# A change to a kernel

A Trainium2 kernel in raw Bass. Each change is traced through the code before it is run; then its result is given, and at the end why.

## The inputs

From the reference program:

~~~python
kernel_name = 'mk_flamingo_gated_d2_seqx_r8_112fb4'
~~~

The reference program's inputs, by name, type and shape:

~~~text
x: float32 [64, 64, 128]
ctx_1024: float32 [64, 64, 128]
g_xattn: float32 [2]
g_ffn: float32 [2]
L0_xattn_wq: float32 [128, 128]
L0_xattn_wk: float32 [128, 128]
L0_xattn_wv: float32 [128, 128]
L0_xattn_wo_w: float32 [128, 128]
L0_xattn_wo_b: float32 [128]
L0_ffn_gate_w: float32 [64, 128]
L0_ffn_gate_bias: float32 [64]
L0_ffn_Wg: float32 [64, 88, 128]
L0_ffn_Wu: float32 [64, 88, 128]
L0_ffn_Wd: float32 [64, 128, 88]
L0_ffn_Sg: float32 [176, 128]
L0_ffn_Su: float32 [176, 128]
L0_ffn_Sd: float32 [128, 176]
L1_xattn_W_q: float32 [128, 128]
L1_xattn_b_q: float32 [128]
L1_xattn_W_k: float32 [128, 128]
L1_xattn_b_k: float32 [128]
L1_xattn_W_v: float32 [128, 128]
L1_xattn_b_v: float32 [128]
L1_xattn_W_o: float32 [128, 128]
L1_xattn_b_o: float32 [128]
L1_ffn_Wg: float32 [128, 8]
L1_ffn_W1: float32 [8, 128, 512]
L1_ffn_b1: float32 [8, 512]
L1_ffn_W2: float32 [8, 512, 128]
L1_ffn_b2: float32 [8, 128]
~~~

## The kernel

This version passes the check below. Parts that the changes do not touch are left out, as marked.

~~~python
import numpy as np
from contextlib import ExitStack
import concourse.bass as bass
from concourse import mybir
ALU = mybir.AluOpType
ACT = mybir.ActivationFunctionType
AX = mybir.AxisListType
F32 = mybir.dt.float32
F32R = mybir.dt.float32r
BF16 = mybir.dt.bfloat16
P = 128
BATCH, SEQ, D = 64, 64, 128
TOK = BATCH * SEQ
HEADS, HD = 16, 8
EPS = 1e-5
MASKED = -1e30
# ... lines 17 to 22 stand in the diff
SHARED = 176
RSCALE = 2.5
ROUTED0 = E0 * I0
ROWS0 = ROUTED0 + SHARED
E1, F1 = 8, 512
# ... lines 28 to 30 left out
C_ID, C_ID2, C_VM, C_JM, C_HM, C_COS, C_SIN, C_BAND, C_TRI, C_END = (
# ... lines 32 to 56 left out
def build(nc, A, out):
    x_dram = A["x"].rearrange("b s d -> (b s) d").rearrange("(t p) d -> p t d", p=P)
    out_dram = out.rearrange("b s d -> (b s) d").rearrange("(t p) d -> p t d", p=P)
    with ExitStack() as ctx:
        def sb(name, shape, dt=F32):
            return ctx.enter_context(nc.sbuf_tensor(name, shape, dt))
        def sem(name):
            return ctx.enter_context(nc.semaphore(name))
        bank = [ctx.enter_context(nc.psum_tensor(f"bank{i}", [P, 512], F32)) for i in range(8)]
        score = bank[0:4]
        w0, w1, w2, w3 = bank[4:8]
        x = sb("x", [P, TOK])
        xn2T = sb("xn2T", [P, TOK])
        rwT = sb("rwT", [P, TOK], F32R)
        cst = sb("cst", [P, C_END])
# ... lines 72 to 79 left out
        mhalf = sb("mhalf", [P, 2])
        idle = sb("idle", [P, 48])
        wq = sb("wq", [P, 2, 2 * P])
        wv = sb("wv", [P, P])
# ... lines 84 to 86 left out
        bcol = sb("bcol", [P, 2])
        bq4 = sb("bq4", [P, 4])
# ... lines 89 to 91 left out
        bvm = sb("bvm", [P, P])
        ctxT = sb("ctxT", [P, 2, GB, 2, SEQ])
        st = sb("st", [P, 2, 2, 6])
        mv = sb("mv", [P, 2, 2, 2])
        ve = sb("ve", [P, 2, 2])
        rs = sb("rs", [P, 2, 2])
        xn = sb("xn", [P, 2, 2, P])
        xnT = sb("xnT", [P, 2, GTOK])
        rope = sb("rope", [P, 4, GTOK])
        qr = sb("qr", [P, GTOK])
        qm = sb("qm", [P, 2, GB, 4, SEQ])
        kr = sb("kr", [P, 2, GTOK])
        vm = sb("vm", [P, 2, GB, STRIPS, VW])
        nmax = sb("nmax", [P, 4, 8], F32R)
        work = sb("work", [P, 4, 512])
        work2 = sb("work2", [P, 3, 512])
        rden = sb("rden", [P, 2, GB, 2])
        rdm = sb("rdm", [P, 2, GB, 2, 2])
        on = sb("on", [P, 2, GB, P])
# ... lines 111 to 119 stand in the diff
        sc = sb("sc", [P, 2 * E0])
        choice = sb("choice", [P, 2 * E0])
# ... lines 122 to 145 left out
            S["ctx"] = [sem(f"ctx_loaded{L}_{i}") for i in range(2)]
# ... lines 147 to 151 left out
        def first(value, n):
            return isinstance(value, int) and value == n
        held = {}
        def hold(eng, semaphore, value):
            eng.wait_ge(semaphore, value)
            if not isinstance(value, int):
                n = held.setdefault((eng.engine, semaphore.name), len(held))
                if eng.engine == mybir.EngineType.Pool:
                    eng.tensor_tensor(idle[:, n:n + 1], mhalf[:, 0:1], mhalf[:, 1:2], ALU.add)
# ... lines 161 to 176 stand in the diff
            S = layers[0]
            def small(L, S):
                pre = f"L{L}_"
                sp.dma_start(gates[:, 0:2], A["g_xattn"].rearrange("(a n) -> a n", a=1).to_broadcast([P, 2])).then_inc(S["weights"], 16)
                sp.dma_start(gates[:, 2:4], A["g_ffn"].rearrange("(a n) -> a n", a=1).to_broadcast([P, 2])).then_inc(S["weights"], 16)
                for n, s in enumerate(("q", "k")):
                    src = A[pre + "w" + s]
                    sp.dma_start(wq[:, n, 0:src.shape[1]], src).then_inc(S["weights"], 16)
                sp.dma_start(wv[:], A[pre + "wv"]).then_inc(S["weights"], 16)
                sp.dma_start(wo[:], A[pre + "wo"]).then_inc(S["weights"], 16)
# ... lines 187 to 217 left out
        def _(pe):
            ident = cst[:, C_ID:C_ID + P]
            def attention(L):
                S = layers[L]
                pe.wait_ge(s_setup, 3)
# ... lines 223 to 243 stand in the diff
                                           start=False, stop=False, skip_group_check=True)
                        mm.then_inc(S["scores"], 1)
                    def shift(u):
                        pe.wait_ge(S["max_done"], M * 4 + (u + 1))
# ... lines 248 to 305 stand in the diff
                            mm = pe.matmul(w[:, h * GTOK:(h + 1) * GTOK], wq[:, n, h * P:(h + 1) * P], rhs,
# ... lines 307 to 382 stand in the diff
                chunks = (46, 32)[L]
                routed = (44, 32)[L]
                pe.wait_ge(s_ffw, (4 * 16, 9 * 16)[L])
                pe.wait_ge(s_sel, 16 * (L + 1))
                pe.wait_ge(S["x2_kept"], GROUPS)
                pe.wait_ge(S["rt_copied"], GROUPS)
                pe.wait_ge(S["x2t_copied"], GROUPS)
                pe.wait_ge(S["o_done"], GROUPS * 4)
                with pe.Fori(0, FGROUPS) as g:
# ... lines 392 to 395 left out
                    def down(c):
                        rows = SHARED // 2 if (L == 0 and c >= routed) else P
# ... lines 398 to 427 left out
                    for t in range(4):
                        mm = pe.transpose(bank[7][:, t * P:(t + 1) * P], ysb[:, t * P:(t + 1) * P], cst[:, C_ID:C_ID + P])
                    mm.then_inc(S["yt"], 1)
# ... lines 431 to 435 left out
        def _(act):
            for L in range(2):
                S = layers[L]
# ... lines 439 to 513 stand in the diff
                with act.Fori(0, FGROUPS) as g:
                    for c in range(chunks):
                        rows = SHARED // 2 if (L == 0 and c >= routed) else P
# ... lines 517 to 519 left out
                        if L == 0:
                            act.activation(work[0:rows, c % 2, :], bank[c % 2][0:rows, :], ACT.Silu).then_inc(S["act"], 1)
                        else:
                            act.activation(work[:, c % 2, :], bank[c % 2][:, :], ACT.Gelu_apprx_tanh,
                                           bias=b1[:, c:c + 1]).then_inc(S["act"], 1)
# ... lines 525 to 527 left out
        def _(dve):
# ... lines 529 to 531 left out
            dve.tensor_copy(band[:], cst[:, C_BAND:C_BAND + 64]).then_inc(s_setup, 1)
            dve.wait_ge(s_x, 64)
            dve.tensor_copy(vm[:, :, :, :, 32:34].rearrange("p a b s c -> p (a b s) c"),
                            cst[:, C_JM:C_JM + 2].unsqueeze(1).to_broadcast([P, 2 * GB * STRIPS, 2])).then_inc(s_ones, 1)
            for L in range(2):
                S = layers[L]
                E = (E0, E1)[L]
                dve.wait_ge(S["tanh"], 1)
                dve.tensor_scalar(gbo[:], brow[:, 0, :], gates[:, L:L + 1], None, ALU.mult)
                if L:
# ... lines 542 to 550 stand in the diff
                        a.then_inc(S["stats"], 1)
                        hold(dve, S["stats"], j + 1)
                        for t in range(2):
                            a = dve.bn_aggr(mv[:, par, t, :], st[:, par, t, :])
                        a.then_inc(S["varp"], 1)
                    def norm_apply():
                        dve.wait_ge(S["rstd"], j * 2 + 2)
                        for t in range(2):
                            a = dve.tensor_scalar(xn[:, par, t, :], x[:, bass.ds(j * GTOK + t * P, P)],
                                                  mv[:, par, t, 0:1], rs[:, par, t:t + 1], ALU.subtract, ALU.mult)
                        a.then_inc(S["xn"], 1)
                    def max_rows(u):
                        dve.wait_ge(S["scores"], M * 4 + (u + 1))
# ... lines 564 to 590 stand in the diff
                                                  cst[:, C_COS + 64 * h:C_COS + 64 * h + 64].unsqueeze(1).to_broadcast([P, GB, 64]),
# ... lines 592 to 600 stand in the diff
                        dve.wait_ge(S["y"], B + 1)
                        dve.wait_ge(S["xb"], B + 1)
                        xs = x[:, bass.ds(B * GTOK, GTOK)]
                        dve.scalar_tensor_tensor(xs, w1[:, 0:GTOK], gates[:, L:L + 1], xb[:, par, :], ALU.mult, ALU.add).then_inc(S["resid"], 1)
                        hold(dve, S["resid"], B + 1)
                        for t in range(2):
                            a = dve.bn_stats(st2[:, t, :], x[:, bass.ds(B * GTOK + t * P, P)])
# ... lines 608 to 638 stand in the diff
                        steps = (10, 5)[L]
                        n = [0]
# ... lines 641 to 664 left out
                        link(dve.scalar_tensor_tensor(wt, wt, (RSCALE, 1.0)[L], wsum[:].unsqueeze(2).to_broadcast([P, 2, E]),
                                                      ALU.mult, ALU.mult))
                        link(dve.tensor_copy(kept, ws))
                        dve.tensor_copy(parts[:, :, 0, :], kept.bitcast(F32).rearrange("p (t e) -> p t e", e=E))
# ... lines 669 to 713 stand in the diff
                dve.wait_ge(S["pt_copied"], GROUPS * 4)
                with dve.Fori(0, FGROUPS) as g:
                    k0 = g * chunks
                    def weigh(c):
# ... lines 718 to 724 left out
                        src = work[:, 2 + c % 2, :] if L == 0 else work[:, c % 2, :]
                        dve.tensor_tensor(work2[:, c % 3, :], src, bank[4 + c % 2][:, :], ALU.mult).then_inc(S["hid"], 1)
                    for c in range(chunks):
                        if L == 0:
                            rows = SHARED // 2 if c >= routed else P
# ... lines 730 to 741 left out
                    dve.scalar_tensor_tensor(xs, bank[7][:, :], gates[:, 2 + L:3 + L], xs, ALU.mult, ALU.add).then_inc(S["x_done"], 1)
                dve.wait_ge(S["x_done"], FGROUPS)
        @block.gpsimd
        def _(pool):
            pool.memset(mhalf[:], -0.5).then_inc(s_half, 1)
            pool.dma_start(sel[:], A["sel0"]).then_inc(s_sel, 16)
            pool.wait_ge(s_half, 1)
            for L in range(2):
                S = layers[L]
# ... lines 751 to 792 stand in the diff
                        vi = val[:, t * 8:t * 8 + 8].unsqueeze(2).to_broadcast([P, 8, 8])
                        gt = cmp[:, 0, t * 64:t * 64 + 64].rearrange("p (i j) -> p i j", j=8)
# ... lines 795 to 806 left out
                def route0(B):
                    n = [0]
                    def link(ins):
                        n[0] += 1
                        ins.then_inc(S["route_p"], 1)
                        hold(pool, S["route_p"], B * 14 + n[0])
                    link(pool.tensor_tensor(gsum[:], gtop[:, :, 0], gtop[:, :, 1], ALU.add))
                    ranks(link, gsum)
                    link(pool.tensor_scalar(rank[:], rank[:], float(TOPG0), None, ALU.is_lt))
                    if not first(B, 0):
                        pool.wait_ge(S["route_v"], B)
                    pool.tensor_tensor(masked[:].rearrange("p (g e) -> p g e", e=8), choice[:].rearrange("p (g e) -> p g e", e=8),
                                       rank[:].unsqueeze(2).to_broadcast([P, 16, 8]), ALU.mult).then_inc(S["p2v"], 1)
                    assert n[0] == 14, n[0]
                def route1(B):
                    n = [0]
                    def link(ins):
                        n[0] += 1
                        ins.then_inc(S["route_p"], 1)
                        hold(pool, S["route_p"], B * 12 + n[0])
                    ranks(link, sg)
                    if not first(B, 0):
                        hold(pool, S["route_v"], B)
                    pool.tensor_scalar(masked[:, 0:16], rank[:], 2.0, None, ALU.is_lt).then_inc(S["p2v"], 1)
                    assert n[0] == 12, n[0]
# ... lines 832 to 835 left out
    I = {k: np.asarray(v) for k, v in inputs.items()}
# ... lines 837 to 867 left out
~~~

## The check

Each version is built for the chip and then run in the instruction-level simulator with its race detector on. The run must end, and the outputs must be finite and agree with the reference within bounds. A version can fail by a data race, a semaphore race, a deadlock, NaN or inf, wrong values, a read of memory that it has not written, or a refusal by the build. The simulator fills memory that was never written with NaN and refuses most reads of bytes that still belong to an earlier tile.

## Change 1, to the kernel above

~~~diff
--- before.py
+++ after.py
@@ -17,6 +17,7 @@
 GB = 4
 GTOK = GB * SEQ
 GROUPS = TOK // GTOK
+LAGS = 8
 STRIPS = 4
 VW = 34
 E0, I0, TOPK0, NG0, TOPG0 = 64, 88, 8, 8, 4
@@ -111,9 +112,9 @@
         aT = sb("aT", [P, GTOK])
         xb = sb("xb", [P, 2, GTOK])
         st2 = sb("st2", [P, 2, 6])
-        mv2 = sb("mv2", [P, 2, 2])
-        ve2 = sb("ve2", [P, 2])
-        rs2 = sb("rs2", [P, 2])
+        mv2 = sb("mv2", [P, 2, 2, 2])
+        ve2 = sb("ve2", [P, 2, 2])
+        rs2 = sb("rs2", [P, 2, 2])
         xn2 = sb("xn2", [P, 2, P])
         ysb = sb("ysb", [P, FTOK])
         sg = sb("sg", [P, 2 * E0])
@@ -161,16 +162,15 @@
                 else:
                     eng.tensor_copy(idle[:, n:n + 1], cst[:, 0:1])
         def slots(eng, step):
-            for j in range(4):
-                step(j, j % 2, True, j >= 1, j >= 2, j >= 3)
-            with eng.Fori(0, (GROUPS - 6) // 2) as i:
+            def has_group(j):
+                return [0 <= j - lag < GROUPS for lag in range(LAGS)]
+            for j in range(LAGS):
+                step(j, j % 2, *has_group(j))
+            with eng.Fori(0, (GROUPS - LAGS) // 2) as i:
                 for h in range(2):
-                    step(i * 2 + 4 + h, h, True, True, True, True)
-            for j in (GROUPS - 2, GROUPS - 1):
-                step(j, j % 2, True, True, True, True)
-            step(GROUPS, 0, False, True, True, True)
-            step(GROUPS + 1, 1, False, False, True, True)
-            step(GROUPS + 2, 0, False, False, False, True)
+                    step(i * 2 + LAGS + h, h, *has_group(LAGS))
+            for j in range(GROUPS, GROUPS + LAGS - 1):
+                step(j, j % 2, *has_group(j))
         @block.sync
         def _(sp):
             sp.dma_start(cst[:], A["cst"]).then_inc(s_const, 16)
@@ -223,21 +223,23 @@
                 pe.wait_ge(S["weights"], N_SMALL[L])
                 if L:
                     pe.wait_ge(layers[0]["x_done"], FGROUPS)
-                def step(j, par, f, m, b, r):
-                    fp, mp = par, 1 - par
-                    M, B, R = j - 1, j - 2, j - 3
+                def step(j, par, n, f, m, v, b, c, r, k):
+                    F, M, V, B, C, K = j - 1, j - 2, j - 3, j - 4, j - 5, j - 7
+                    odd = 1 - par
+                    def peeled(*js):
+                        return isinstance(j, int) and j in js
                     def scores(u):
                         if u == 0:
                             pe.wait_ge(S["k_done"], M + 1)
                             pe.wait_ge(S["q_masked"], M + 1)
-                        if not first(j, 1):
+                        if not first(M, 0):
                             pe.wait_ge(S["probs"], M * 4 + (u - 3))
                         rows = slice(32 * u, 32 * u + 32)
                         for bb in range(GB):
                             for p in range(2):
                                 c = (bb * 2 + p) * SEQ
-                                mm = pe.matmul(score[u][:, c:c + SEQ], qm[rows, mp, bb, 2 * p:2 * p + 2, :],
-                                               kr[rows, mp, bb * SEQ:(bb + 1) * SEQ],
+                                mm = pe.matmul(score[u][:, c:c + SEQ], qm[rows, par, bb, 2 * p:2 * p + 2, :],
+                                               kr[rows, par, bb * SEQ:(bb + 1) * SEQ],
                                                start=(bb == 0 and p == 0), stop=False, skip_group_check=True)
                         if L == 0:
                             mm = pe.matmul(score[u][:, :], idb[:], band[:].unsqueeze(1).to_broadcast([P, 8, 64]),
@@ -248,58 +250,32 @@
                         pe.matmul(score[u][:, :], idr[:], nmax[:, u, :].unsqueeze(2).to_broadcast([P, 8, 64]),
                                   start=False, stop=True, skip_group_check=True).then_inc(S["shifted"], 1)
                     def turn(u):
-                        pe.wait_ge(S["probs"], M * 4 + (u + 1))
-                        w = (w0, w1)[u % 2]
-                        if u == 0:
-                            if f:
-                                pe.wait_ge(S["xt_copied"], j + 1)
-                            else:
-                                pe.wait_ge(S["v_masked"], GROUPS)
-                        if u == 1 and b:
-                            pe.wait_ge(S["resid"], B + 1)
-                        if u == 2:
-                            pe.wait_ge(S["pt_copied"], M * 4 + 1)
-                        if u == 3:
-                            if b:
-                                pe.wait_ge(S["lg_read"], B + 1)
-                            else:
-                                pe.wait_ge(S["pt_copied"], M * 4 + 2)
+                        pe.wait_ge(S["probs"], V * 4 + (u + 1))
+                        w = (w0, w3, w3, w3)[u]
+                        if u == 0 and not (isinstance(j, int) and j - 2 >= GROUPS):
+                            pe.wait_ge(S["k_read"], j - 1)
+                        if u == 1 and k:
+                            pe.wait_ge(S["rt_copied"], K + 1)
                         for bb in range(GB):
                             mm = pe.transpose(w[:, bb * P:(bb + 1) * P], work[:, u, bb * P:(bb + 1) * P], ident)
                         mm.then_inc(S["pt"], 1)
                     def values(u):
-                        pe.wait_ge(S["pt_copied"], M * 4 + (u + 1))
-                        w = (w3, w2)[u % 2]
+                        pe.wait_ge(S["pt_copied"], V * 4 + (u + 1))
+                        w = w2
                         if u == 0:
-                            pe.wait_ge(S["v_done"] if L else S["v_masked"], M + 1)
-                            if r:
-                                pe.wait_ge(S["rt_copied"], R + 1)
-                            elif b:
-                                pe.wait_ge(S["o_done"], M * 4 - 1)
-                            else:
-                                pe.wait_ge(S["k_read"], M + 1)
-                        if u == 1:
-                            if b:
-                                pe.wait_ge(S["x2t_copied"], B + 1)
-                            else:
-                                pe.wait_ge(S["q_read"], j + 1)
-                        if u == 2:
-                            if f:
-                                pe.wait_ge(S["k_read"], j + 1)
-                            else:
-                                pe.wait_ge(S["o_done"], M * 4 + 1)
-                        if u == 3:
-                            pe.wait_ge(S["o_done"], M * 4 + 2)
+                            pe.wait_ge(S["v_done" if L else "v_masked"], V + 1)
+                        if not (u == 0 and first(V, 0)):
+                            pe.wait_ge(S["o_done"], V * 4 + u)
                         for bb in range(GB):
                             mm = pe.matmul(w[:, bb * VW:(bb + 1) * VW], work2[:, u % 2, bb * P:(bb + 1) * P],
-                                           vm[:, mp, bb, u, :], start=True, stop=True)
+                                           vm[:, odd, bb, u, :], start=True, stop=True)
                         mm.then_inc(S["op"], 1)
                     def turn_x():
-                        pe.wait_ge(S["xn"], j + 1)
-                        if not first(j, 0):
-                            pe.wait_ge(S["v_masked"], j)
-                        for t in range(2):
-                            mm = pe.transpose(w0[:, t * P:(t + 1) * P], xn[:, fp, t, :], ident)
+                        pe.wait_ge(S["xn"], F + 1)
+                        if not v and not first(F, 0):
+                            pe.wait_ge(S["k_read"], F)
+                        for t in range(2):
+                            mm = pe.transpose(w0[:, t * P:(t + 1) * P], xn[:, odd, t, :], ident)
                         mm.then_inc(S["xt"], 1)
                     def project(n, w, rhs, done):
                         for h in range(2 - L):
@@ -307,76 +283,82 @@
                                            start=True, stop=True)
                         mm.then_inc(done, 1)
                     def project_q():
-                        if b:
-                            pe.wait_ge(S["at_copied"], B + 1)
-                        elif m:
-                            pe.wait_ge(S["q_read"], j)
-                        pe.wait_ge(S["xt_copied"], j + 1)
-                        project(0, w2, xnT[:, fp, :], S["qp"])
+                        pe.wait_ge(S["xt_copied"], F + 1)
+                        project(0, w0, xnT[:, odd, :], S["qp"])
                     def project_k():
-                        if m:
-                            pe.wait_ge(S["o_done"], M * 4 + 1)
-                        pe.wait_ge(S["ctx"][fp], (j - fp) * 16 + 32)
-                        project(1, w3, ctxT[:, fp, :, 0, :], S["kp"])
+                        pe.wait_ge(S["ctx"][odd], (F - odd) * 16 + 32)
+                        pe.wait_ge(S["q_read"], F + 1)
+                        project(1, w0, ctxT[:, odd, :, 0, :], S["kp"])
                     def project_v():
-                        if m:
-                            pe.wait_ge(S["pt_copied"], M * 4 + 3)
+                        if c:
+                            pe.wait_ge(S["lg_read"], C + 1)
+                        elif b:
+                            pe.wait_ge(S["resid"], B + 1)
+                        elif not first(F, 0):
+                            pe.wait_ge(S["v_masked"], F)
                         for bb in range(GB):
-                            mm = pe.matmul(w0[:, bb * P:(bb + 1) * P], ctxT[:, fp, bb, :, :], wv[:], start=True, stop=True)
+                            mm = pe.matmul(w1[:, bb * P:(bb + 1) * P], ctxT[:, odd, bb, :, :], wv[:], start=True, stop=True)
                         mm.then_inc(S["vp"], 1)
                     def back_attn():
                         pe.wait_ge(S["o_done"], B * 4 + 4)
+                        if peeled(GROUPS + 2, GROUPS + 3):
+                            pe.wait_ge(S["lg_read"], C)
+                        else:
+                            pe.wait_ge(S["v_masked"], j - 1)
                         for bb in range(GB):
-                            mm = pe.matmul(w2[:, bb * SEQ:(bb + 1) * SEQ], on[:, par, bb, :], cst[:, C_ID2:C_ID2 + 64],
+                            mm = pe.matmul(w1[:, bb * SEQ:(bb + 1) * SEQ], on[:, par, bb, :], cst[:, C_ID2:C_ID2 + 64],
                                            start=True, stop=True)
                         mm.then_inc(S["at"], 1)
                     def back_out():
                         pe.wait_ge(S["at_copied"], B + 1)
-                        pe.wait_ge(S["pt_copied"], B * 4 + 4)
                         for t in range(2):
                             mm = pe.matmul(w1[:, t * P:(t + 1) * P], aT[:, t * P:(t + 1) * P], wo[:], start=True, stop=True)
                         mm.then_inc(S["y"], 1)
                     def back_turn():
-                        pe.wait_ge(S["xn2"], B + 1)
-                        if f:
-                            pe.wait_ge(S["q_read"], j + 1)
-                        for t in range(2):
-                            mm = pe.transpose(w2[:, t * P:(t + 1) * P], xn2[:, t, :], ident)
+                        pe.wait_ge(S["xn2"], C + 1)
+                        if b:
+                            pe.wait_ge(S["resid"], B + 1)
+                        else:
+                            pe.wait_ge(S["lg_read"], C)
+                        for t in range(2):
+                            mm = pe.transpose(w1[:, t * P:(t + 1) * P], xn2[:, t, :], ident)
                         mm.then_inc(S["x2t"], 1)
                     def back_logits():
-                        pe.wait_ge(S["x2t_copied"], B + 1)
-                        if m:
-                            pe.wait_ge(S["pt_copied"], M * 4 + 2)
+                        pe.wait_ge(S["x2t_copied"], C + 1)
                         E = (E0, E1)[L]
                         for t in range(2):
                             mm = pe.matmul(w1[:, t * E:(t + 1) * E], ysb[:, t * P:(t + 1) * P], wr[:, 0:E], start=True, stop=True)
                         mm.then_inc(S["lg"], 1)
                     def back_weights():
                         E = (E0, E1)[L]
-                        pe.wait_ge(S["route_v"], R + 1)
-                        if b:
-                            if m:
-                                pe.wait_ge(S["o_done"], M * 4 - 1)
-                            else:
-                                pe.wait_ge(S["o_done"], GROUPS * 4)
+                        pe.wait_ge(S["route_v"], K + 1)
+                        if not v:
+                            pe.wait_ge(S["rt_copied"], K)
                         for t in range(2):
                             mm = pe.transpose(w3[0:2 * E, t * P:(t + 1) * P], rw[:, t * 2 * E:(t + 1) * 2 * E], ident)
                         mm.then_inc(S["rt"], 1)
-                    if m: scores(0); scores(1)
+                    if m: scores(0)
+                    if k: back_weights()
+                    if v: turn(0)
                     if b: back_attn()
+                    if m: scores(1)
+                    if v: values(0); turn(1)
+                    if m: shift(0)
+                    if b: back_out()
                     if f: turn_x()
-                    if m: shift(0); scores(2); shift(1)
-                    if b: back_out()
-                    if r: back_weights()
-                    if m: turn(0); scores(3); shift(2)
+                    if m: scores(2)
+                    if v: values(1); turn(2)
+                    if m: shift(1)
                     if f: project_q()
-                    if m: turn(1); values(0); shift(3)
-                    if b: back_turn()
+                    if c: back_turn()
+                    if m: scores(3)
+                    if v: values(2); turn(3)
+                    if m: shift(2)
                     if f: project_k()
-                    if m: turn(2); values(1)
-                    if b: back_logits()
+                    if c: back_logits()
+                    if v: values(3)
+                    if m: shift(3)
                     if f: project_v()
-                    if m: turn(3); values(2); values(3)
                 slots(pe, step)
             def mixture(L):
                 S = layers[L]
@@ -439,75 +421,79 @@
                 E = (E0, E1)[L]
                 act.wait_ge(S["weights"], N_SMALL[L])
                 act.activation(gates[:], gates[:], ACT.Tanh).then_inc(S["tanh"], 1)
-                def load_ctx(j, par):
-                    src = A["ctxT"][:, bass.ds(j * GTOK, GTOK)].rearrange("d (b s) -> d b s", s=SEQ)
-                    for u in range(2):
-                        act.dma_start(ctxT[:, par, :, u, :], src).then_inc(S["ctx"][par], 16)
                 scale = (HD ** 0.5, HD ** -0.5)[L]
-                def step(j, par, f, m, b, r):
-                    M, B, R = j - 1, j - 2, j - 3
+                def step(j, par, n, f, m, v, b, c, r, k):
+                    F, M, V, B, C, K = j - 1, j - 2, j - 3, j - 4, j - 5, j - 7
+                    odd = 1 - par
+                    def load_context():
+                        if not (first(j, 0) or first(j, 1)):
+                            act.wait_ge(S["vp"], j - 1)
+                        src = A["ctxT"][:, bass.ds(j * GTOK, GTOK)].rearrange("d (b s) -> d b s", s=SEQ)
+                        for u in range(2):
+                            act.dma_start(ctxT[:, par, :, u, :], src).then_inc(S["ctx"][par], 16)
                     def copy_turned(u):
-                        act.wait_ge(S["pt"], M * 4 + (u + 1))
-                        act.activation(work2[:, u % 2, :], (w0, w1)[u % 2][:, :], ACT.Copy).then_inc(S["pt_copied"], 1)
+                        act.wait_ge(S["pt"], V * 4 + (u + 1))
+                        act.activation(work2[:, u % 2, :], (w0, w3, w3, w3)[u][:, :], ACT.Copy).then_inc(S["pt_copied"], 1)
                     def exps(u):
                         act.wait_ge(S["shifted"], M * 4 + (u + 1))
                         act.activation(work[:, u, :], score[u][:, :], ACT.Exp, scale=scale).then_inc(S["probs"], 1)
-                    if first(j, 0):
-                        load_ctx(0, 0)
-                    if f and not first(j, GROUPS - 1):
-                        if not first(j, 0):
-                            act.wait_ge(S["vp"], j)
-                        load_ctx(j + 1, 1 - par)
-                    if b:
+                    def keep_weights():
+                        act.wait_ge(S["rt"], K + 1)
+                        act.activation(rwT[0:2 * E, bass.ds(K * GTOK, GTOK)], w3[0:2 * E, 0:GTOK], ACT.Copy).then_inc(S["rt_copied"], 1)
+                    def copy_attn():
                         act.wait_ge(S["at"], B + 1)
-                        act.activation(aT[:], w2[:, 0:GTOK], ACT.Copy).then_inc(S["at_copied"], 1)
-                    if f:
-                        act.wait_ge(S["xt"], j + 1)
-                        act.activation(xnT[:, par, :], w0[:, 0:GTOK], ACT.Copy).then_inc(S["xt_copied"], 1)
-                    if m:
-                        exps(0)
-                        exps(1)
-                    if r:
-                        act.wait_ge(S["rt"], R + 1)
-                        act.activation(rwT[0:2 * E, bass.ds(R * GTOK, GTOK)], w3[0:2 * E, 0:GTOK], ACT.Copy).then_inc(S["rt_copied"], 1)
-                    if m:
-                        copy_turned(0)
-                        exps(2)
-                    if m:
-                        copy_turned(1)
-                        exps(3)
-                    if f and L == 1:
-                        act.wait_ge(S["qp"], j + 1)
-                        if first(j, 0):
-                            act.wait_ge(S["prep"], 1)
+                        act.activation(aT[:], w1[:, 0:GTOK], ACT.Copy).then_inc(S["at_copied"], 1)
+                    def copy_xn():
+                        act.wait_ge(S["xt"], F + 1)
+                        act.activation(xnT[:, odd, :], w0[:, 0:GTOK], ACT.Copy).then_inc(S["xt_copied"], 1)
+                    def copy_xn2():
+                        if isinstance(C, int) and C > 0:
+                            act.wait_ge(S["x2_kept"], C)
+                        act.wait_ge(S["x2t"], C + 1)
+                        act.activation(ysb[:, 0:GTOK], w1[:, 0:GTOK], ACT.Copy).then_inc(S["x2t_copied"], 1)
+                    def mask_queries():
+                        if L == 0:
+                            act.wait_ge(S["q_roped"], F + 1)
+                        else:
+                            act.wait_ge(S["qp"], F + 1)
+                            if first(F, 0):
+                                act.wait_ge(S["prep"], 1)
                         for h in range(4):
-                            a = act.activation(qm[:, par, :, h, :], w2[:, 0:GTOK].rearrange("p (b s) -> p b s", s=SEQ), ACT.Identity,
-                                               bias=bq4[:, h:h + 1], scale=cst[:, C_HM + h:C_HM + h + 1])
+                            if L == 0:
+                                a = act.activation(qm[:, odd, :, h, :], qr[:].rearrange("p (b s) -> p b s", s=SEQ), ACT.Copy,
+                                                   scale=cst[:, C_HM + h:C_HM + h + 1])
+                            else:
+                                a = act.activation(qm[:, odd, :, h, :], w0[:, 0:GTOK].rearrange("p (b s) -> p b s", s=SEQ), ACT.Identity,
+                                                   bias=bq4[:, h:h + 1], scale=cst[:, C_HM + h:C_HM + h + 1])
                         a.then_inc(S["q_masked"], 1)
-                    if b:
-                        act.wait_ge(S["x2t"], B + 1)
-                        act.activation(ysb[:, 0:GTOK], w2[:, 0:GTOK], ACT.Copy).then_inc(S["x2t_copied"], 1)
-                    if f and L == 0:
-                        act.wait_ge(S["q_roped"], j + 1)
-                        for h in range(4):
-                            a = act.activation(qm[:, par, :, h, :], qr[:].rearrange("p (b s) -> p b s", s=SEQ), ACT.Copy,
-                                               scale=cst[:, C_HM + h:C_HM + h + 1])
-                        a.then_inc(S["q_masked"], 1)
-                    if m:
-                        copy_turned(2)
-                    if b:
-                        act.wait_ge(S["lg"], B + 1)
+                    def read_logits():
+                        act.wait_ge(S["lg"], C + 1)
                         if L == 0:
                             act.activation(sg[:], w1[:, 0:2 * E0], ACT.Exp, scale=-1.0).then_inc(S["lg_read"], 1)
                         else:
                             act.activation(sg[:, 0:2 * E1], w1[:, 0:2 * E1], ACT.Copy).then_inc(S["lg_read"], 1)
-                        act.wait_ge(S["x2t_copied"], B + 1)
-                        act.activation(xn2T[:, bass.ds(B * GTOK, GTOK)], ysb[:, 0:GTOK], ACT.Copy).then_inc(S["x2_kept"], 1)
-                        if L == 1:
-                            act.wait_ge(S["v2a"], B + 1)
-                            act.activation(sc[:, 0:2 * E1], choice[:, 0:2 * E1], ACT.Exp).then_inc(S["a2v"], 1)
-                    if m:
-                        copy_turned(3)
+                    def keep_xn2():
+                        act.wait_ge(S["x2t_copied"], C + 1)
+                        act.activation(xn2T[:, bass.ds(C * GTOK, GTOK)], ysb[:, 0:GTOK], ACT.Copy).then_inc(S["x2_kept"], 1)
+                    if n: load_context()
+                    if k: keep_weights()
+                    if v: copy_turned(0)
+                    if b: copy_attn()
+                    if v: copy_turned(1)
+                    if m: exps(0)
+                    if f: copy_xn()
+                    if v: copy_turned(2)
+                    if m: exps(1)
+                    if f and L == 1: mask_queries()
+                    if c: copy_xn2()
+                    if v: copy_turned(3)
+                    if m: exps(2)
+                    if c: read_logits(); keep_xn2()
+                    if f and L == 0: mask_queries()
+                    if m: exps(3)
+                    if c and L == 1:
+                        act.wait_ge(S["v2a"], C + 1)
+                        act.activation(sc[:, 0:2 * E1], choice[:, 0:2 * E1], ACT.Exp).then_inc(S["a2v"], 1)
                 slots(act, step)
                 chunks = (46, 32)[L]
                 routed = (44, 32)[L]
@@ -542,9 +528,9 @@
                     dve.tensor_tensor(bvm[:].rearrange("p (s c) -> p s c", c=32), brow[:, 1, :].rearrange("p (s c) -> p s c", c=32),
                                       cst[:, C_VM:C_VM + 32].unsqueeze(1).to_broadcast([P, 4, 32]), ALU.mult)
                 dve.tensor_scalar(bq4[:], cst[:, C_HM:C_HM + 4], bcol[:, 0:1] if L else 0.0, None, ALU.mult).then_inc(S["prep"], 1)
-                def step(j, par, f, m, b, r):
-                    M, B, R = j - 1, j - 2, j - 3
-                    mp = 1 - par
+                def step(j, par, n, f, m, v, b, c, r, k):
+                    F, M, V, B, C, R = j - 1, j - 2, j - 3, j - 4, j - 5, j - 6
+                    odd = 1 - par
                     def norm_stats():
                         for t in range(2):
                             a = dve.bn_stats(st[:, par, t, :], x[:, bass.ds(j * GTOK + t * P, P)])
@@ -564,27 +550,27 @@
                         dve.tensor_reduce(nmax[:, u, :], score[u][:].rearrange("p (a k) -> p a k", k=SEQ), AX.X, ALU.max,
                                           negate=True).then_inc(S["max_done"], 1)
                     def outs(u):
-                        w = (w3, w2)[u % 2]
-                        dve.wait_ge(S["op"], M * 4 + (u + 1))
+                        w = w2
+                        dve.wait_ge(S["op"], V * 4 + (u + 1))
                         o = w[:, 0:GB * VW].rearrange("p (b c) -> p b c", c=VW)
-                        dve.reciprocal(rden[:, mp, :, :], o[:, :, 32:34]).then_inc(S["rden"], 1)
-                        dve.wait_ge(S["rden"], M * 4 + (u + 1))
-                        dve.tensor_tensor(rdm[:, mp, :, :, :], rden[:, mp, :, :].unsqueeze(3).to_broadcast([P, GB, 2, 2]),
+                        dve.reciprocal(rden[:, odd, :, :], o[:, :, 32:34]).then_inc(S["rden"], 1)
+                        dve.wait_ge(S["rden"], V * 4 + (u + 1))
+                        dve.tensor_tensor(rdm[:, odd, :, :, :], rden[:, odd, :, :].unsqueeze(3).to_broadcast([P, GB, 2, 2]),
                                           cst[:, C_JM:C_JM + 2].unsqueeze(1).unsqueeze(1).to_broadcast([P, GB, 2, 2]),
                                           ALU.mult).then_inc(S["rdm"], 1)
-                        dve.wait_ge(S["rdm"], M * 4 + (u + 1))
-                        dve.tensor_tensor(on[:, mp, :, 32 * u:32 * u + 32].rearrange("p b (h d) -> p b h d", d=HD),
+                        dve.wait_ge(S["rdm"], V * 4 + (u + 1))
+                        dve.tensor_tensor(on[:, odd, :, 32 * u:32 * u + 32].rearrange("p b (h d) -> p b h d", d=HD),
                                           o[:, :, 0:32].rearrange("p b (h d) -> p b h d", d=HD),
-                                          rdm[:, mp, :, :, :].rearrange("p b q r -> p b (q r)").unsqueeze(3).to_broadcast([P, GB, 4, HD]),
+                                          rdm[:, odd, :, :, :].rearrange("p b q r -> p b (q r)").unsqueeze(3).to_broadcast([P, GB, 4, HD]),
                                           ALU.mult).then_inc(S["o_done"], 1)
                     def rotate(n, w, ready, read):
-                        dve.wait_ge(ready, j + 1)
+                        dve.wait_ge(ready, F + 1)
                         if n == 0:
-                            if not first(j, 0):
-                                dve.wait_ge(S["q_roped"], j)
+                            if not first(F, 0):
+                                dve.wait_ge(S["q_roped"], F)
                         else:
-                            if not first(j, 0):
-                                dve.wait_ge(S["k_done"], j)
+                            if not first(F, 0):
+                                dve.wait_ge(S["k_done"], F)
                         for h in range(2):
                             a = dve.tensor_tensor(rope[:, 2 * n + h, :].rearrange("p (b s) -> p b s", s=SEQ),
                                                   w[:, h * GTOK:(h + 1) * GTOK].rearrange("p (b s) -> p b s", s=SEQ),
@@ -592,9 +578,9 @@
                                                   ALU.mult)
                         a.then_inc(read, 1)
                     def mask_values():
-                        dve.wait_ge(S["vp"], j + 1)
-                        dve.tensor_tensor(vm[:, par, :, :, 0:32],
-                                          w0[:].rearrange("p (b s c) -> p b s c", b=GB, c=32),
+                        dve.wait_ge(S["vp"], F + 1)
+                        dve.tensor_tensor(vm[:, odd, :, :, 0:32],
+                                          w1[:].rearrange("p (b s c) -> p b s c", b=GB, c=32),
                                           cst[:, C_VM:C_VM + 32].unsqueeze(1).unsqueeze(1).to_broadcast([P, GB, 4, 32]),
                                           ALU.mult).then_inc(S["v_masked"], 1)
                     def residual():
@@ -608,31 +594,31 @@
                         a.then_inc(S["stats2"], 1)
                         hold(dve, S["stats2"], B + 1)
                         for t in range(2):
-                            a = dve.bn_aggr(mv2[:, t, :], st2[:, t, :])
+                            a = dve.bn_aggr(mv2[:, par, t, :], st2[:, t, :])
                         a.then_inc(S["varp2"], 1)
                     def norm2_apply():
-                        dve.wait_ge(S["rstd2"], B * 2 + 2)
-                        for t in range(2):
-                            a = dve.tensor_scalar(xn2[:, t, :], x[:, bass.ds(B * GTOK + t * P, P)],
-                                                  mv2[:, t, 0:1], rs2[:, t:t + 1], ALU.subtract, ALU.mult)
+                        dve.wait_ge(S["rstd2"], C * 2 + 2)
+                        for t in range(2):
+                            a = dve.tensor_scalar(xn2[:, t, :], x[:, bass.ds(C * GTOK + t * P, P)],
+                                                  mv2[:, odd, t, 0:1], rs2[:, odd, t:t + 1], ALU.subtract, ALU.mult)
                         a.then_inc(S["xn2"], 1)
                     def route_scores():
-                        dve.wait_ge(S["lg_read"], B + 1)
+                        dve.wait_ge(S["lg_read"], C + 1)
                         dve.tensor_scalar(sc[:], sg[:], 1.0, None, ALU.add).then_inc(S["v2a"], 1)
-                        dve.wait_ge(S["v2a"], B * 3 + 1)
+                        dve.wait_ge(S["v2a"], C * 3 + 1)
                         dve.reciprocal(sc[:], sc[:]).then_inc(S["v2a"], 1)
-                        dve.wait_ge(S["v2a"], B * 3 + 2)
+                        dve.wait_ge(S["v2a"], C * 3 + 2)
                         dve.tensor_tensor(choice[:].rearrange("p (t e) -> p t e", e=E0), sc[:].rearrange("p (t e) -> p t e", e=E0),
                                           brow[:, 1, 0:E0].unsqueeze(1).to_broadcast([P, 2, E0]), ALU.add).then_inc(S["v2a"], 1)
-                        hold(dve, S["v2a"], B * 3 + 3)
+                        hold(dve, S["v2a"], C * 3 + 3)
                         for g in range(16):
                             a = dve.max(gtop[:, g, :], choice[:, g * 8:(g + 1) * 8])
                         a.then_inc(S["v2p"], 1)
                     def route_logits():
                         lg = sg[:, 0:2 * E1].rearrange("p (t e) -> p t e", e=E1)
-                        dve.wait_ge(S["lg_read"], B + 1)
+                        dve.wait_ge(S["lg_read"], C + 1)
                         dve.tensor_reduce(top8[:, 0, 0:2], lg, AX.X, ALU.max).then_inc(S["v2p"], 1)
-                        dve.wait_ge(S["v2p"], B + 1)
+                        dve.wait_ge(S["v2p"], C + 1)
                         dve.tensor_tensor(choice[:, 0:2 * E1].rearrange("p (t e) -> p t e", e=E1), lg,
                                           top8[:, 0, 0:2].unsqueeze(2).to_broadcast([P, 2, E1]), ALU.subtract).then_inc(S["v2a"], 1)
                     def route_weights():
@@ -669,45 +655,28 @@
                         dve.tensor_tensor(parts[:, :, 1, :], wt, kept.bitcast(F32).rearrange("p (t e) -> p t e", e=E),
                                           ALU.subtract).then_inc(S["route_v"], 1)
                         assert n[0] == steps, n[0]
-                    if f:
-                        norm_stats()
-                    if m:
-                        max_rows(0)
-                        max_rows(1)
-                    if f:
-                        norm_apply()
-                    if m:
-                        max_rows(2)
-                    if b:
-                        residual()
-                    if r:
-                        route_weights()
-                    if m:
-                        max_rows(3)
-                    if f and L == 0:
-                        rotate(0, w2, S["qp"], S["q_read"])
-                    if b:
-                        norm2_apply()
-                    if m:
-                        outs(0)
-                    if f:
-                        if L == 0:
-                            rotate(1, w3, S["kp"], S["k_read"])
-                        else:
-                            dve.wait_ge(S["kp"], j + 1)
-                            dve.tensor_scalar(kr[:, par, :], w3[:, 0:GTOK], bcol[:, 1:2], None, ALU.add).then_inc(S["k_done"], 1)
-                    if m:
-                        outs(1)
-                    if f:
-                        mask_values()
-                    if b:
-                        if L == 0:
-                            route_scores()
-                        else:
-                            route_logits()
-                    if m:
-                        outs(2)
-                        outs(3)
+                    def bias_keys():
+                        dve.wait_ge(S["kp"], F + 1)
+                        dve.tensor_scalar(kr[:, odd, :], w0[:, 0:GTOK], bcol[:, 1:2], None, ALU.add).then_inc(S["k_done"], 1)
+                    if c: norm2_apply()
+                    if m: max_rows(0)
+                    if n: norm_stats()
+                    if m: max_rows(1)
+                    if v: outs(0)
+                    if b: residual()
+                    if m: max_rows(2)
+                    if v: outs(1)
+                    if f and L == 0: rotate(0, w0, S["qp"], S["q_read"])
+                    if m: max_rows(3)
+                    if v: outs(2)
+                    if f and L == 0: rotate(1, w0, S["kp"], S["k_read"])
+                    if f and L == 1: bias_keys()
+                    if v: outs(3)
+                    if f: mask_values()
+                    if n: norm_apply()
+                    if r: route_weights()
+                    if c and L == 0: route_scores()
+                    if c and L == 1: route_logits()
                 slots(dve, step)
                 chunks = (46, 32)[L]
                 routed = (44, 32)[L]
@@ -751,42 +720,44 @@
                 pool.wait_ge(S["prep"], 1)
                 if L:
                     pool.dma_start(sel1, A["sel1"]).then_inc(s_sel, 16)
-                def step(j, par, f, m, b, r):
-                    M, B, R = j - 1, j - 2, j - 3
-                    if b:
-                        if not first(B, 0):
-                            pool.wait_ge(S["resid"], B)
-                        pool.tensor_tensor(xb[:, par, :].rearrange("p (t d) -> p t d", d=P),
-                                           x[:, bass.ds(B * GTOK, GTOK)].rearrange("p (t d) -> p t d", d=P),
+                def step(j, par, n, f, m, v, b, c, r, k):
+                    F, V, B, R = j - 1, j - 3, j - 4, j - 6
+                    odd = 1 - par
+                    def add_bias():
+                        if not (first(V, 0) or first(V, 1)):
+                            pool.wait_ge(S["resid"], V - 1)
+                        pool.tensor_tensor(xb[:, odd, :].rearrange("p (t d) -> p t d", d=P),
+                                           x[:, bass.ds(V * GTOK, GTOK)].rearrange("p (t d) -> p t d", d=P),
                                            gbo[:].unsqueeze(1).to_broadcast([P, 2, P]), ALU.add).then_inc(S["xb"], 1)
-                    if f:
-                        hold(pool, S["varp"], j + 1)
-                        pool.tensor_scalar(ve[:, par, :], mv[:, par, :, 1], EPS, None, ALU.add).then_inc(S["rstd"], 1)
-                        pool.wait_ge(S["rstd"], j * 2 + 1)
-                        pool.tensor_tensor(rs[:, par, :], ve[:, par, :], mhalf[:], ALU.pow).then_inc(S["rstd"], 1)
-                    if b:
-                        hold(pool, S["varp2"], B + 1)
-                        pool.tensor_scalar(ve2[:], mv2[:, :, 1], EPS, None, ALU.add).then_inc(S["rstd2"], 1)
-                        pool.wait_ge(S["rstd2"], B * 2 + 1)
-                        pool.tensor_tensor(rs2[:], ve2[:], mhalf[:], ALU.pow).then_inc(S["rstd2"], 1)
-                    if f and L == 0:
-                        pool.wait_ge(S["q_read"], j + 1)
-                        if not first(j, 0):
-                            pool.wait_ge(S["q_masked"], j)
+                    def deviation(varp, rstd, group, var, plus, inverse):
+                        hold(pool, varp, group + 1)
+                        pool.tensor_scalar(plus, var, EPS, None, ALU.add).then_inc(rstd, 1)
+                        pool.wait_ge(rstd, group * 2 + 1)
+                        pool.tensor_tensor(inverse, plus, mhalf[:], ALU.pow).then_inc(rstd, 1)
+                    def rope_queries():
+                        pool.wait_ge(S["q_read"], F + 1)
+                        if not first(F, 0):
+                            pool.wait_ge(S["q_masked"], F)
                         pool.tensor_tensor(qr[:], rope[:, 0, :], rope[:, 1, :], ALU.add).then_inc(S["q_roped"], 1)
-                        pool.wait_ge(S["k_read"], j + 1)
-                        pool.tensor_tensor(kr[:, par, :], rope[:, 2, :], rope[:, 3, :], ALU.add).then_inc(S["k_done"], 1)
-                    if f and L == 1:
-                        pool.wait_ge(S["v_masked"], j + 1)
-                        v = vm[:, par, :, :, 0:32]
-                        pool.tensor_tensor(v, v, bvm[:].rearrange("p (s c) -> p s c", c=32).unsqueeze(1).to_broadcast([P, GB, 4, 32]),
+                    def rope_keys():
+                        pool.wait_ge(S["k_read"], F + 1)
+                        pool.tensor_tensor(kr[:, odd, :], rope[:, 2, :], rope[:, 3, :], ALU.add).then_inc(S["k_done"], 1)
+                    def bias_values():
+                        pool.wait_ge(S["v_masked"], F + 1)
+                        vals = vm[:, odd, :, :, 0:32]
+                        pool.tensor_tensor(vals, vals, bvm[:].rearrange("p (s c) -> p s c", c=32).unsqueeze(1).to_broadcast([P, GB, 4, 32]),
                                            ALU.add).then_inc(S["v_done"], 1)
-                    if b and L == 0:
-                        pool.wait_ge(S["v2p"], B + 1)
-                        route0(B)
-                    if b and L == 1:
-                        pool.wait_ge(S["lg_read"], B + 1)
-                        route1(B)
+                    if r and L == 0:
+                        pool.wait_ge(S["v2p"], R + 1)
+                        route0(R)
+                    if r and L == 1:
+                        pool.wait_ge(S["lg_read"], R + 1)
+                        route1(R)
+                    if b: deviation(S["varp2"], S["rstd2"], B, mv2[:, par, :, 1], ve2[:, par, :], rs2[:, par, :])
+                    if f and L == 0: rope_queries(); rope_keys()
+                    if n: deviation(S["varp"], S["rstd"], j, mv[:, par, :, 1], ve[:, par, :], rs[:, par, :])
+                    if v: add_bias()
+                    if f and L == 1: bias_values()
                 def ranks(link, val):
                     for t in range(2):
                         vj = val[:, t * 8:t * 8 + 8].unsqueeze(1).to_broadcast([P, 8, 8])
~~~

### Trace

1. The hunks, in order.
 - `LAGS = 8` is added.
 - `mv2`, `ve2`, `rs2` gain a parity dimension.
 - `slots` now peels eight steps, loops, and drains seven.
 - PE: stages use F=j-1, M=j-2, V=j-3, B=j-4, C=j-5, K=j-7. Banks move: `w0` for turn 0, xn, q, k; `w1` for values projection, attention, y, x2, logits; `w2` for outs; `w3` for turns 1 to 3 and routing weights.
 - ACT: same stages, including context loads, `copy_turned`, `exps` and the writer of `sg`.
 - DVE: bank and parity renames, `norm2_apply` at C, `route_weights` at R=j-6, `route_scores`/`route_logits` at C.
 - Pool: `route0`/`route1` at R, `add_bias` at V, `deviation` for B and j.

2. Loop counts. GROUPS = 4096/256 = 16. The peeled steps are 0 to 7, the Fori makes (16-8)/2 = 4 trips for steps 8 to 15, and the drain covers 16 to 22. K at step 22 is 15, so every stage gets 16 groups. Parity at `LAGS + h` equals h.

3. Is `w0` safe? `turn(0)` waits `k_read >= j-1`: at step 8 it needs 7, given by F=6 in step 7. At step 17 it needs 16, available; at 18 the wait is skipped, with no f since step 16. `turn_x` follows `values(0)`, which waits `pt_copied >= V*4+1`. `project_q` waits `xt_copied`, and `project_k` waits `q_read >= F+1`. Without v, `turn_x` waits `k_read >= F`. The bank is handed over each time. Which instruction increments `q_read` and `k_read` in layer 1 is in omitted semaphore lines; the earlier code waited on both there too.

4. Is `w1` safe? `back_attn` waits `v_masked >= j-1` (step 17: 16, reachable), and steps 18 and 19 wait `lg_read >= C` instead. `back_out` waits `at_copied`; `back_turn` waits `resid >= B+1`, or `lg_read >= C` when b has ended; `back_logits` waits `x2t_copied`; `project_v` waits `lg_read >= C+1`. At step 4 it waits `resid >= 1`. Closed.

5. `w2` and `w3`. Each `values(u)` waits `o_done >= V*4+u`, so DVE has finished the previous read. `turn(1)` waits `rt_copied >= K+1`; `turn(2)` follows `values(1)` with `pt_copied >= V*4+2`; `turn(3)` follows `values(2)`. `back_weights` follows the preceding step's `values(3)`, or waits `rt_copied >= K` without v. Both banks close.

6. Shared SBUF in attention. `exps(u)` writes `work[:, u]` for M after ACT itself waited on `pt` in `copy_turned(u)` for V, so the transpose has read it. `copy_turned(2)` waits on `turn(2)`, issued after `values(0)`; the Trainium skill states that matmuls complete in program order, so `work2[:, 0]` is free. The context load waits `vp >= j-1`, meaning group j-2 of the same parity was consumed. `xb[odd]` for V waits `resid >= V-1`, covering group V-2.

7. Could a cycle form? `residual(B)` needs `xb >= B+1`, which Pool posts one step earlier. `norm2_apply(C)` needs Pool's `deviation(B)` of the preceding step. Pool's route at R needs `v2p` from the preceding step's C. `norm_apply(j)` sits behind `mask_values`, but PE's `turn_x` consumes it only at the following step. No cycle appears at steps 0 to 8 or in the drain.

8. Parity of the second norm: `bn_aggr` writes `mv2[:, par]` at step j for B; `norm2_apply` reads `odd` one step later as C, which is the same slot. `xn2` is single, but DVE's preceding-step route at C waits `lg_read`, after `back_turn` read it. Closed.

9. Routing scratch, layer 0. `route_scores(C)` writes `choice` and `gtop` after `route_weights(R)`, whose inputs depend on Pool's `p2v`; the wait itself is in omitted lines. Pool's layer-0 ranks read `gsum`, not `sg`. DVE reads `sg` into `sc`, and ACT's next overwrite is behind `xn2`, posted by DVE later than that read and its `v2a` wait. Layer 0 closes.

10. Routing scratch, layer 1. Pool runs `ranks(link, sg)`, and `vi = val[:, t * 8:t * 8 + 8]` shows that it reads `sg` itself. ACT writes it in `act.activation(sg[:, 0:2 * E1], w1[:, 0:2 * E1], ACT.Copy)`. Pool now does group R=j-6 in the same step in which ACT writes group C=j-5. At step 6 Pool reads group 0's logits while ACT will write group 1's over them. What holds ACT back?
 - `read_logits` waits only `lg >= C+1` = 2.
 - PE's `back_logits` waits `x2t_copied >= 2`, and `back_turn` waits `xn2 >= 2` and `resid >= 3`.
 - `norm2_apply(1)` waits `rstd2 >= 4`, posted by Pool in step 5 as `deviation` for B=1. That precedes Pool's `route1(0)` in step 6.
 - `residual(2)` needs `xb >= 3`, also Pool step 5.

11. Is there an indirect order? Pool's step-6 signals are `route_p`, `p2v` (group 0), `rstd2` (group 2), `rstd` (group 6), `xb` (group 3) and `v_done` (group 5). Their users are `route_weights` and `norm_apply` at the end of DVE step 6, then `norm2_apply` and `residual` in step 7, and `values` in step 8. PE before `back_logits` in step 6 needs `xn` of group 5 and `v_done` of group 3, both older. `back_weights` has no group yet at step 6; at step 7 it needs `route_v >= 1`, again one group behind that step's Pool route. No chain from the step-6 ranks reaches the step-6 write of `sg`.

12. Before the change, Pool ran `route1(B)` in the step that produced the logits, and the next group's `varp2`/`rstd2` work came behind it on Pool. That chain gated `xn2` and so the next `sg` write. Moving the route to a later step, ahead of `deviation(B)` of a newer group, breaks the chain. `sg` stays single-buffered, and Pool's `lg_read >= R+1` covers only the read-after-write side.

13. Weighing: banks, counts, tail steps and layer 0 hold. The riskiest place is layer 1's `sg`, where ACT's write of group j-5 and Pool's rank reads of group j-6 are unordered from step 6 on. Typical timing may let Pool read first, so values could still be right, but the race detector should find two unordered accesses. A data race is forecast.

Verdict before the run: it fails with a data race (chance of passing: 13 in 100).

### Result

The version failed with a data race.

~~~text
RaceCondition: Single-core race (core 0)
WRITE(sg) without proper synchronization with prior op READ(sg) which is Pool instruction #513, but this WRITE is only synchronized with Pool instructions through #511.
Prior Instruction I-8620 :  PL TensorTensor wait:S[lg_read1]>=1 out=[dt.float32@cmp_set:[[256, 128], [1, 64]]] in=[dt.float32@sg_set:[[128, 128], [0, 8], [1, 8]], dt.float32@sg_set:[[128, 128], [1, 8], [0, 8]]] op=AluOpType.subtract  update:S[route_p1]++1
Current Instruction I-4421 : ACT Activation wait:S[lg1]>=2 out=[dt.float32@sg_set:[[128, 128], [1, 16]]] in=[dt.float32@bank5_set:[[512, 128], [1, 16]], 0, 1, 0] func=ActivationFunctionType.Copy  update:S[lg_read1]++1
~~~

## Trying a fix

Step 10 found this: Pool #513, after `lg_read1 >= 1`, reads group 0's `sg`; ACT, after `lg1 >= 2`, overwrites it, ordered only through #511. ACT must wait for `route1`'s twelve `route_p` steps of group C-1, right before its layer-1 copy.

~~~diff
--- before.py
+++ after.py
@@ -472,4 +472,6 @@
                             act.activation(sg[:], w1[:, 0:2 * E0], ACT.Exp, scale=-1.0).then_inc(S["lg_read"], 1)
                         else:
+                            if not first(C, 0):
+                                act.wait_ge(S["route_p"], C * 12)
                             act.activation(sg[:, 0:2 * E1], w1[:, 0:2 * E1], ACT.Copy).then_inc(S["lg_read"], 1)
                     def keep_xn2():
~~~

At `C * 12` every linked rank step of group C-1 has finished, and Pool holds on each `route_p` count before the next, so no later increment races the wait. Pool runs that route first in the same step; it needs only ACT's preceding `lg_read` and DVE's preceding `route_v`, so no cycle appears. The left-out waits of `route_weights`, and a second fault behind this one, remain the risk; a pass is likelier. Chance of passing: 85 in 100.

The patched version passed the check.

The pass confirms, in the simulator, the order of ACT's copy after Pool's ranks and shows no further fault; the patched version was not run on a chip. It cures the fault. ACT's copy and the work behind it give up running ahead of that step's ranks; a second `sg` slot by parity would be another remedy. The forecast's "needs only" is too narrow: Pool must also finish its preceding step, with waits such as `v_masked`. Part of `ranks` is left out: that its twelve linked steps cover every read of `sg` rests on the assert, the message and the pass.

## Why change 1 failed

The rule, from code and message: a wait protects an overwrite only if it reaches, directly or through other engines' waits, a count posted when the last read completes or later. Formerly Pool's later `rstd2` posts, through `xn2`, supplied that order.

A chip could be harmed: the Trainium skill's architecture page says that engines run in parallel and that unsynchronised access to the same memory is a real hazard. Late ranks could read the next group's logits.

The trace in hindsight. The forecast was right. Steps 10 and 11 decided it and hold: the first set the two groups against each other, the second searched the other signals. Step 12 named the lost protection. Step 3 left the layer 1 increments of `q_read` and `k_read` to omitted lines, and step 9 did so for the wait on `p2v`. Step 5's "Each" and step 7's `v2p` are too wide: `values(0)` of group 0 skips the `o_done` wait, and in layer 1 Pool's route waits on `lg_read` instead of `v2p`; neither touches the fault. Step 13's remark on typical timing is a guess. The patched version's pass, with only a layer 1 wait added, settles for the simulator the doubts about layer 0, the banks, the drain and deadlock.

To carry over. When a pipelined reader on one engine is moved to a later step than the writer of its single buffer, follow the next write's waits back to the reader's engine and check that they reach an increment posted when the last read completes or later, not merely one from before it.
